# A change to a kernel

A Trainium2 kernel in raw Bass. Each change is traced through the code before it is run; then its result is given, and at the end why.

## The inputs

The reference program's inputs, by name, type and shape:

~~~text
L0_attn_u: float32 [4, 1024, 256]
L0_attn_Wq: float32 [256, 256]
L0_attn_bq: float32 [256]
L0_attn_Wk: float32 [256, 256]
L0_attn_bk: float32 [256]
L0_attn_Wv: float32 [256, 256]
L0_attn_bv: float32 [256]
L0_attn_ssm_k_kernel: float32 [256, 512]
L0_attn_ssm_k_D: float32 [256]
L0_attn_ssm_kernel: float32 [32, 512]
L0_attn_D: float32 [32]
L0_attn_Wo: float32 [256, 256]
L0_attn_bo: float32 [256]
L0_ffn_Wr: float32 [256, 8]
L0_ffn_W1: float32 [8, 256, 1024]
L0_ffn_W2: float32 [8, 1024, 256]
L0_c: float32 [4, 256]
L0_wmod: float32 [256, 1536]
~~~

## The kernel

This version passes the check below. Parts that the changes do not touch are left out, as marked.

~~~python
from contextlib import ExitStack, contextmanager
import numpy as np
import concourse.bass as bass
from concourse import mybir
ALU = mybir.AluOpType
ACT = mybir.ActivationFunctionType
AX = mybir.AxisListType
F32 = mybir.dt.float32
I32 = mybir.dt.int32
U32 = mybir.dt.uint32
F32R = mybir.dt.float32r
P = 128
B, L, D = 4, 1024, 256
TB = L // P
TILES = B * TB
DC = D // P
# ... lines 17 to 31 left out
E, F, TOPK = 8, 1024, 2
TOKENS = B * L
CAP = -(-TOKENS * TOPK * 5 // (4 * E))
SLOTS = E * CAP
FC = F // P
BLOCKS = CAP // P
NB = (4, 3, 3)
GROUPS = len(NB)
# ... lines 40 to 42 left out
PAIRS = (E - 2) // 2
WIDE = 3 * D + E
ROW = 2 * D + E
OUT_ROWS = TOKENS + CAP
LISTS = E * BLOCKS
# ... lines 48 to 58 left out
BITS = 30
LOGIT_BANK = (2, 2, 0, 1)
# ... lines 61 to 65 left out
def constants():
# ... lines 67 to 73 left out
    token = (np.arange(B)[None, None, :] * L + np.arange(TB)[None, :, None] * P + p[:, None, None]).reshape(P, TILES)
# ... lines 75 to 77 left out
    return {
# ... lines 79 to 83 left out
        "group_before": (same & (p[:, None] < p[None, :])).astype(np.float32),
        "digit_int": np.tile(np.append(4 ** np.arange(BITS // 2 - 1, -1, -1)[:, None] * np.arange(1, 4), [0, 0, 0]).astype(np.int32), (P, 1)),
        "expert_id": np.tile(np.arange(E, dtype=np.float32), (P, 1)),
        "slot_base": ((p // 16) * CAP).astype(np.float32)[:, None],
# ... lines 88 to 92 left out
    def link(self, instruction):
        self.n += 1
        instruction.then_inc(self.sem, 1)
        self.eng.wait_ge(self.sem, self.base + self.n)
# ... lines 97 to 104 left out
def adaln_block(nc, u, w_qkv, b_all, k_taps, kD, ssm, sD, w_out, Wr, W1, W2, cT, wmod, K, out):
    with ExitStack() as ctx:
        def sb(name, shape, dt=F32):
            return ctx.enter_context(nc.sbuf_tensor(name, shape, dt))
        def sem(name):
            return ctx.enter_context(nc.semaphore(name))
        qkv = sb("qkv", [P, TILES, WIDE])
        qkv_at = nc.sbuf_base - 4 * TILES * WIDE
        arena = sb("arena", [P, ARENA])
        arena_at = nc.sbuf_base - 4 * ARENA
        qkv_r = nc.alloc_sbuf_tensor_at("qkv_rounded", [P, TILES, WIDE], F32R, offset=qkv_at)
        arena_r = nc.alloc_sbuf_tensor_at("arena_rounded", [P, ARENA], F32R, offset=arena_at)
        ps = ctx.enter_context(nc.psum_tensor("ps", [P, 8, BANK], F32))
# ... lines 118 to 120 left out
        def parts_at(name, starts, shape):
            return [nc.alloc_sbuf_tensor_at(f"{name}_{part}", shape, F32R, offset=arena_at + 4 * start)
# ... lines 123 to 154 left out
        kv_buf = [region(R1 + 2048 * i, 2048).rearrange("p (t j i) -> p t j i", t=TILES, i=NJ) for i in range(2)]
        kv_parts = [parts(f"kv{i}", FT + 4096 * i, [P, 2048]) for i in range(2)]
        toep_raw = [region(start, TOEP) for start in (KK0 + 3328, MA0 + 2 * TOEP)]
        toep_parts = [parts(f"toep{i}", start, [P, TOEP]) for i, start in enumerate((KK0, MA0))]
        qy = [region(T0 + 512 * g, 512).rearrange("p (t j i) -> p t j i", t=2 * B, i=NJ) for g in range(4)]
        mod_d = region(R2, 4096).rearrange("p (b m d) -> p b m d", b=B, m=4)
        x_again = [region(FT + 2048 * i, 2048).rearrange("p (t d) -> p t d", t=TB) for i in range(2)]
        yT = region(IT, 2048).rearrange("p (c t) -> p c t", c=DC)
        h2T = [region(start, 2048).rearrange("p (c t) -> p c t", c=DC) for start in (R1, R1 + 2048, IT + 2048, IT)]
        wo_gated = region(KK0, 4 * DC * D).rearrange("p (b c n) -> p b c n", b=B, c=DC)
# ... lines 165 to 171 stand in the diff
        is_gt = region(T0 + 256, 256)
        is_eq = region(T0 + 512, 256)
        scan = region(T0 + 768, 256)
        rank = region(T0 + 1024, 256)
        keep = region(T0 + 1280, 256)
        ones_l = region(T0 + 1536, 256)
        junk = [region(T0 + start, 256) for start in (1792, 3072, 3328)]
        picked = region(T0 + 2048, 256).rearrange("p (t e) -> p t e", t=TILES)
        top_i = region(T0 + 2304, 256).bitcast(U32).rearrange("p (t e) -> p t e", t=TILES)
        gate_cols = region(T0 + 2816, 256).rearrange("p (r e b q) -> p r e b q", r=2, e=E, b=B)
        row_max, row_sum = (region(T0 + 2560 + TILES * i, TILES) for i in range(2))
        chosen = region(T0 + 2048, 512).rearrange("p (r t e) -> p r t e", r=2, t=TILES)
# ... lines 184 to 186 left out
        table = region(T0 + 3584, P + 2 * LISTS + TILES)
        lane, block_id, code, trash = (table[:, lo:hi] for lo, hi in (
            (0, P), (P, P + LISTS), (P + LISTS, P + LISTS + TILES), (P + LISTS + TILES, P + 2 * LISTS + TILES)))
# ... lines 190 to 192 left out
        code_0 = arena_r[:, KK0:KK0 + TILES * BLOCKS].rearrange("p (t n) -> p t n", n=BLOCKS)
        code_of = [arena_r[:, start:start + TILES * REST].rearrange("p (t n) -> p t n", n=REST)
                   for start in (KK0 + TILES * BLOCKS, IT)]
# ... lines 196 to 203 left out
        gate_rows, x_rows, prob_rows = (qkv[:, 16:16 + BLOCKS, lo:hi] for lo, hi in ((D, 2 * D), (2 * D, 3 * D), (3 * D, WIDE)))
        turned_marks = [region(R2 + 768 + 1024 * i, P) for i in range(2)]
        ident = sb("ident_sb", [P, P])
        group_ones = sb("group_ones_sb", [P, P])
        group_before = sb("group_before_sb", [P, P])
        sign = sb("sign_sb", [P, 2])
        eps = sb("eps", [P, 1])
        unread = sb("unread", [P, 1])
        c_sb = sb("c_sb", [P, DC, B])
        c_exp = sb("c_exp", [P, DC, B])
        siluT = sb("siluT", [P, DC, B])
        modT = sb("modT", [P, 4, DC, B])
        stats = sb("stats", [P, TB, 6])
        mean_var = sb("mean_var", [P, TB, 2])
        std = sb("std", [P, TB])
        shift = sb("shift", [P, TB])
        wr_sb = sb("wr_sb", [P, DC, E])
        sD_sb = sb("sD_sb", [HEADS, 1])
        digit_int = sb("digit_int_sb", [P, 3 * BITS // 2 + 3], I32)
        reached = sb("reached", [P, 3])
        expert_id = sb("expert_id_sb", [P, E])
        slot_base = sb("slot_base_sb", [P, 1])
        theta = sb("theta", [P, 1], I32)
        base = sb("base", [P, 3], I32)
        cand = sb("cand", [P, 3], I32)
# ... lines 229 to 236 stand in the diff
        chain_v, chain_g = sem("vector_chain"), sem("gpsimd_chain")
        idle_set, x_half_in, var_half, std_half, shift_half, h_half, wmod_late_in = (
            sem(n) for n in ("idle_set", "x_half_in", "var_half", "std_half", "shift_half", "h_half", "wmod_late_in"))
        consts_in, c_in, w_qkv_in, kk_in, kD_in, ssm_in, wmod_in, bias_in, dft_in, idft_in = (
            sem(n) for n in ("consts_in", "c_in", "w_qkv_in", "kk_in", "kD_in", "ssm_in", "wmod_in",
                             "bias_in", "dft_in", "idft_in"))
        eps_set, exp_c, siluT_ready, modT_psum, modT_ready, mod_psum, mod_read, mod_ready, mod_out = (
            sem(n) for n in ("eps_set", "exp_c", "siluT_ready", "modT_psum", "modT_ready", "mod_psum", "mod_read",
# ... lines 245 to 268 left out
        shift_ready, norm2_ready, h2_psum, h2_ready, h2T_psum, h2T_ready, logit_psum, logit_ready = (
            sem(n) for n in ("shift_ready", "norm2_ready", "h2_psum", "h2_ready", "h2T_psum", "h2T_ready",
                             "logit_psum", "logit_ready"))
        ones_ready = sem("ones_ready")
        centred, exp_done, gate_ready, gateT_psum, count_ready, count_psum, slots_ready, slotT_psum = (
            sem(n) for n in ("centred", "exp_done", "gate_ready", "gateT_psum", "count_ready",
                             "count_psum", "slots_ready", "slotT_psum"))
# ... lines 276 to 289 left out
        def rows_of(b, lo, hi):
            return tile_view[:, :, bass.ds(b, 1), lo:hi].rearrange("p t o n -> p t (o n)")
        def mod_of(table, b, m, shape):
            return table[:, bass.ds(b, 1), m, :].to_broadcast(shape)
# ... lines 294 to 311 left out
        def join_parities(dst, src):
            even, odd = (parity_tiles(src, o) for o in range(2))
            nc.vector.tensor_tensor(dst[:, 0:JR // 2], even, odd, ALU.add)
            return nc.vector.tensor_tensor(dst[:, JR // 2:JR], even, odd, ALU.subtract)
# ... lines 316 to 321 left out
        def turned_half(link):
            nc.vector.scalar_tensor_tensor(s_re[:, :, 1], s_im[:, :, 0], sign[:, 1:2], s_re[:, :, 1], ALU.mult, ALU.add)
            link(nc.vector.scalar_tensor_tensor(s_im[:, :, 1], s_re[:, :, 0], sign[:, 0:1], s_im[:, :, 1], ALU.mult, ALU.add))
        def taps_of(unit):
            return (part[:, :, columns(unit)].unsqueeze(2).to_broadcast([P, JR, 2, COLS]) for part in (kk_real, kk_imag))
        def real_products(link, unit):
            k_re, k_im = taps_of(unit)
            nc.vector.tensor_tensor(t0, k_re, s_re, ALU.mult)
            link(nc.vector.tensor_tensor(t1, k_im, s_im, ALU.mult))
        def real_difference(link):
            link(nc.vector.tensor_tensor(t0, t0, t1, ALU.subtract))
        def imaginary_products(link, unit):
            k_re, k_im = taps_of(unit)
            nc.vector.tensor_tensor(t1, k_re, s_im, ALU.mult)
            link(nc.vector.tensor_tensor(s_re, k_im, s_re, ALU.mult))
        def imaginary_sum(link):
            link(nc.vector.tensor_tensor(s_im, t1, s_re, ALU.add))
        def folded_product(dve, link, unit):
            if unit >= 3:
                dve.wait_ge(conv_psum, CT * (unit - 2))
            for parity, op in enumerate((ALU.add, ALU.subtract)):
# ... lines 343 to 359 left out
        def _(sp):
# ... lines 361 to 368 left out
            sp.dma_start(bias, b_all.to_broadcast([P, 4 * D])).then_inc(bias_in, 16)
# ... lines 370 to 375 left out
            for dst, name in ((sign, "sign"), (group_ones, "group_ones"),
                              (group_before, "group_before"), (digit_int, "digit_int"),
                              (expert_id, "expert_id"),
                              (slot_base, "slot_base")):
                sp.dma_start(dst[:], K[name]).then_inc(consts_in, 16)
            sp.dma_start(wr_sb[:], Wr.rearrange("(c p) e -> p c e", p=P)).then_inc(consts_in, 16)
# ... lines 382 to 395 left out
            for unit in range(UNITS):
                e = slice(2 * D + columns(unit).start, 2 * D + columns(unit).stop)
                for parity in range(2):
                    sp.wait_ge(conv_ready, CT * unit + CT + (parity + 1) * CT // 2)
                    for half in range(2):
                        sp.dma_start(tile_view[parity::2, half::2, unit // 2, e],
                                     k_stage[half * P // 2:(half + 1) * P // 2, parity::2, columns(unit)]).then_inc(k_turned[unit % 2], 16)
# ... lines 403 to 406 left out
            for h in range(HEADS):
# ... lines 408 to 410 left out
                if h == 1:
                    sp.dma_start(woT, w_out.rearrange("(c p) n -> p c n", p=P)).then_inc(wo_in, 16)
                    for b in range(B):
                        sp.dma_start(mod_d[:, b].rearrange("p m d -> p (m d)"),
                                     mod_dram[b:b + 1, :].to_broadcast([P, 4 * D])).then_inc(mod_d_in, 16)
                if h == 3:
                    sp.wait_ge(mod_d_in, 16 * B)
                if 4 <= h < 4 + B:
                    sp.dma_start(row_tiles[h - 4, :, :, 0:D],
                                 mod_d[:, h - 4, 3:4, :].to_broadcast(ALL)).then_inc(gates_out, 16)
# ... lines 421 to 446 left out
            for e in range(2, E):
# ... lines 448 to 450 left out
        def _(pool):
# ... lines 452 to 457 left out
            nc.gpsimd.tensor_tensor(ssm_pad[0:HEADS, TOEP - 1:TOEP], ssm_pad[0:HEADS, TOEP - 1:TOEP], sD_sb[:],
                                    ALU.add).then_inc(ssm_ready, 2)
            pool.wait_ge(w_qkv_high, 1)
            nc.gpsimd.tensor_tensor(wqkv_parts[0][1][:], wqkvT[:, 0], wqkv_parts[0][0][:].bitcast(F32),
                                    ALU.subtract).then_inc(w_qkv_low, 1)
            for b in range(B):
                for g in range(4):
                    high, low = (hT_parts[b % 2][a][:, g % 2, g // 2 * BANK:(g // 2 + 1) * BANK] for a in range(2))
                    pool.wait_ge(hT_high, 4 * b + g + 1)
                    nc.gpsimd.tensor_tensor(low, h_full[g % 2], high.bitcast(F32), ALU.subtract).then_inc(hT_low, 1)
                    if b == 0 and g == 1:
                        pool.wait_ge(kk_in, 16)
                        pool.wait_ge(kD_in, 16)
                        nc.gpsimd.tensor_tensor(kkT[0:1, 0, :], kkT[0:1, 0, :], kD_row[0:1, :], ALU.add).then_inc(kkT_ready, 1)
            with pool.Fori(0, HEADS // 2) as hh:
                for s in range(2):
                    h = hh * 2 + s
                    pool.wait_ge(toep_high, h + 1)
                    nc.gpsimd.tensor_tensor(toep_parts[s][1][:], backwards(toep_raw[s]), toep_parts[s][0][:].bitcast(F32),
                                            ALU.subtract).then_inc(toep_low, 1)
                    for g in range(4):
                        pool.wait_ge(kv_high, 4 * h + g + 1)
                        quarter = slice(512 * g, 512 * g + 512)
                        nc.gpsimd.tensor_tensor(kv_parts[s][1][:, quarter], kv_flat[s][:, quarter],
                                                kv_parts[s][0][:, quarter].bitcast(F32), ALU.subtract).then_inc(kv_low, 1)
            def weights_low(e, pieces):
                q = e % 2
                for piece in pieces:
                    pool.wait_ge(w_high, PIECES * e + piece + 1)
                    nc.gpsimd.tensor_tensor(w_piece(q, 1, piece), raw_piece(q, piece), w_piece(q, 0, piece).bitcast(F32),
                                            ALU.subtract).then_inc(w_low, 1)
# ... lines 489 to 494 left out
            def add_rows(e, g):
                for j in range(FIRST_BLOCK[g], FIRST_BLOCK[g] + NB[g]):
# ... lines 497 to 501 left out
                    nc.gpsimd.indirect_dma_start(
                        out[:, :], bass.IndirectOffsetOnAxis(ap=to_row[:, column:column + 1], axis=0),
                        y_sb[column % RING], None, compute_op=ALU.add).then_inc(added[column % RING], 16)
# ... lines 505 to 511 left out
            for e in range(E):
                for g in range(GROUPS):
                    if e + 1 < E:
                        weights_low(e + 1, (PIECES_OF if e else PIECES_OF_FIRST)[g])
                    add_rows(e, g)
                    if e + 1 < E:
# ... lines 518 to 524 left out
        def _(act):
# ... lines 526 to 537 left out
            def normalize_x(b):
                act.wait_ge(var_ready, b + 1)
                first = TB // 2 if b == 0 else 0
                nc.scalar.activation(std[:, first:TB], mean_var[:, first:TB, 1], ACT.Sqrt, bias=eps[:]).then_inc(std_ready, 1)
                act.wait_ge(x_shift_ready, b + 1)
                scaled_rows(b, range(first, TB)).then_inc(h_ready, 1)
            def h_high(b, pieces=range(4)):
                for g in pieces:
                    half, dc = g // 2, g % 2
                    act.wait_ge(h_full_ready, 4 * b + g + 1)
                    copy(hT_parts[b % 2][0][:, dc, half * BANK:(half + 1) * BANK], h_full[g % 2]).then_inc(hT_high, 1)
# ... lines 549 to 561 left out
            for half in range(2):
                act.wait_ge(kk_spec_psum, half + 1)
                nc.scalar.activation(kk_parity[:, 1024 * half:1024 * half + 1024],
                                     ps[:, 2 * half:2 * half + 2].rearrange("p a n -> p (a n)"),
# ... lines 566 to 605 left out
            def normalize(b):
# ... lines 607 to 609 left out
                for half in range(2):
                    for t in range(half * TB // 2, (half + 1) * TB // 2):
                        last = nc.scalar.activation(tile_view[:, t, b, 2 * D:3 * D], tile_view[:, t, b, D:2 * D], ACT.Identity,
                                                    scale=std[:, t:t + 1], bias=shift[:, t:t + 1])
                    last.then_inc(norm2_ready, 1)
            def h2_turned(b):
                for g in range(4):
                    half, dc = g // 2, g % 2
                    act.wait_ge(h2T_psum, 4 * b + g + 1)
                    nc.scalar.activation(h2T[b][:, dc, half * BANK:(half + 1) * BANK], ps[:, 2 + g % 2], ACT.Identity,
# ... lines 620 to 626 stand in the diff
                    act.wait_ge(h2_psum, 4 * b + m + 1)
                    copy(tile_view[:, 2 * m:2 * m + 2, b, 2 * D:3 * D],
                         ps[:, 6 + m % 2].rearrange("p (t d) -> p t d", t=2)).then_inc(h2_ready, 1)
            act.wait_ge(consts_in, 16 * 7)
            copy(group_ones_r, group_ones[:]).then_inc(ones_ready, 1)
            y_turned(0)
            y_turned(1)
            normalize(0)
            for b in range(B):
# ... lines 636 to 652 left out
            for k, width in enumerate((BLOCKS, REST)):
                act.wait_ge(mark_psum, k + 1)
                copy(turned_marks[k][0:width, :], ps[0:width, 4 + k, 0:P]).then_inc(mark_copied, 1)
# ... lines 656 to 659 left out
            def groups(pair, ks):
                for k in ks:
                    e, g, n, kb, local = at(pair, k)
                    width = NB[g] * P
                    for f in range(FC):
                        act.wait_ge(hid_psum, FC * n + f + 1)
                        nc.scalar.activation(hid_parts[0][:, BANK * f:BANK * f + width], ps[:, f % 4, 0:width],
# ... lines 667 to 688 left out
        def _(dve):
            chain = Chain(dve, chain_v)
            link = chain.link
            def tt(o, a, b_, op):
                return nc.vector.tensor_tensor(o, a, b_, op)
# ... lines 694 to 700 left out
            def finish_stats(b):
                if b >= 1:
                    dve.wait_ge(h_ready, b)
                first = TB // 2 if b == 0 else 0
                for t in range(first, TB):
# ... lines 706 to 708 left out
                link(nc.vector.reciprocal(std[:, first:TB], std[:, first:TB]))
                dve.wait_ge(var_ready, b + 1)
                nc.vector.scalar_tensor_tensor(shift[:, first:TB], mean_var[:, first:TB, 0], -1.0, std[:, first:TB],
                                               ALU.mult, ALU.mult).then_inc(x_shift_ready, 1)
                dve.wait_ge(x_shift_ready, b + 1)
            def first_half_stats():
# ... lines 715 to 722 left out
                link(nc.vector.reciprocal(std[:, 0:TB // 2], std[:, 0:TB // 2]))
                dve.wait_ge(var_half, 1)
                nc.vector.scalar_tensor_tensor(shift[:, 0:TB // 2], mean_var[:, 0:TB // 2, 0], -1.0, std[:, 0:TB // 2],
                                               ALU.mult, ALU.mult).then_inc(shift_half, 1)
                dve.wait_ge(shift_half, 1)
            def h_rows(b, pieces=range(4)):
                for g in pieces:
# ... lines 730 to 733 left out
                    nc.vector.tensor_scalar(h_full[g % 2], ps[:, g], modT[:, 2, dc, b:b + 1], modT[:, 0, dc, b:b + 1],
                                            ALU.mult, ALU.add).then_inc(h_full_ready, 1)
            def clamp(m):
                v = mod_row[0:B, m * D:(m + 1) * D]
                link(nc.vector.tensor_scalar(clamp_b[0:B, :], v, -1.0, None, ALU.mult))
                nc.vector.tensor_scalar(clamp_a[0:B, :], v, 0.0, 2.0, ALU.is_ge, ALU.mult)
                link(tt(clamp_b[0:B, :], clamp_b[0:B, :], v, ALU.max))
                nc.vector.tensor_scalar_max(clamp_b[0:B, :], clamp_b[0:B, :], 0.25)
                link(nc.vector.tensor_scalar_add(clamp_a[0:B, :], clamp_a[0:B, :], -1.0))
                link(tt(v, clamp_a[0:B, :], clamp_b[0:B, :], ALU.mult))
# ... lines 744 to 752 left out
            def taps_joined():
# ... lines 754 to 756 left out
                for dst, part in ((kk_real, real), (kk_imag, imag)):
                    last = join_parities(dst.unsqueeze(2), kk_parity_view[:, part])
                link(last)
                dve.sem_inc(taps_ready, 1)
            def qkv_rows(b, t):
                dve.wait_ge(qkv_psum, TB * b + t + 1)
                bank = 4 + 2 * (t % 2)
                tt(qkv[:, t * B + b, 0:3 * D], ps[:, bank:bank + 2].rearrange("p a n -> p (a n)")[:, 0:3 * D], bias[:, 0:3 * D],
                   ALU.add).then_inc(qkv_ready, 1)
# ... lines 766 to 804 left out
            link(nc.vector.reciprocal(c_exp[:], c_exp[:]))
            tt(siluT[:], c_sb[:], c_exp[:], ALU.mult).then_inc(siluT_ready, 1)
# ... lines 807 to 817 left out
            tt(wqkv_parts[1][1][:], wqkvT[:, 1], wqkv_parts[1][0][:].bitcast(F32), ALU.subtract).then_inc(w_qkv_low, 1)
# ... lines 819 to 863 left out
            def first_products(h, b):
                k_i = tile_view[:, :, b, h * NJ + 2 * D:(h + 1) * NJ + 2 * D].unsqueeze(2).to_broadcast([P, TB, NJ, NJ])
                v_j = tile_view[:, :, b, h * NJ + D:(h + 1) * NJ + D].unsqueeze(3).to_broadcast([P, TB, NJ, NJ])
                return tt(kv_buf[h][:, b::B], k_i, v_j, ALU.mult)
            def products(h, s):
                for g in range(4):
                    tiles = slice(8 * g, 8 * g + 8)
                    k_i = qkv[:, tiles, bass.ds(h * NJ + 2 * D, NJ)].unsqueeze(2).to_broadcast([P, 8, NJ, NJ])
                    v_j = qkv[:, tiles, bass.ds(h * NJ + D, NJ)].unsqueeze(3).to_broadcast([P, 8, NJ, NJ])
                    tt(kv_buf[s][:, tiles], k_i, v_j, ALU.mult).then_inc(kv_ready, 1)
            def gate_and_sum(h, s):
                for g in range(4):
                    tiles = slice(8 * g, 8 * g + 8)
                    q_i = qkv[:, tiles, bass.ds(h * NJ, NJ)].unsqueeze(2).to_broadcast([P, 8, NJ, NJ])
                    dve.wait_ge(mix_psum, 4 * h + g + 6)
                    tt(qy[g], ps[:, 4 * s + g].rearrange("p (t j i) -> p t j i", t=8, i=NJ), q_i,
                       ALU.mult).then_inc(mix_read, 1)
                    dve.wait_ge(mix_read, 4 * h + g + 1 + 8)
                    dve.sem_inc(waited, 1)
                    nc.vector.tensor_reduce(qkv[:, tiles, bass.ds(h * NJ, NJ)],
                                            qy[g], AX.X, ALU.add).then_inc(head_summed, 1)
# ... lines 885 to 899 left out
            tt(bo_gated, bias[:, 3 * D:4 * D].unsqueeze(1).to_broadcast([P, B, D]), mod_d[:, :, 0, :], ALU.mult).then_inc(bo_ready, 1)
            gate_and_sum(HEADS - 2, 0)
            for b in range(B):
                tt(wo_gated[:, b], woT, mod_d[:, b, 0:1, :].to_broadcast([P, DC, D]), ALU.mult).then_inc(wo_ready, 1)
            gate_and_sum(HEADS - 1, 1)
            def add_bias(b):
                dve.wait_ge(bo_ready, 1)
                dve.wait_ge(x_again_in[b % 2], 16 * (b // 2 + 1))
                tt(x_again[b % 2], x_again[b % 2], bo_gated[:, b:b + 1, :].to_broadcast(ALL), ALU.add).then_inc(x_ready, 1)
            def residual(b):
# ... lines 910 to 912 left out
                tt(rows_of(b, D, 2 * D), att, x_again[b % 2], ALU.add).then_inc(x2_ready, 1)
# ... lines 914 to 919 left out
                for t in range(TB):
                    last = nc.vector.bn_aggr(mean_var[:, t, :], stats[:, t, :])
                last.then_inc(var2_ready, 1)
                dve.wait_ge(std2_ready, b + 1)
                link(nc.vector.reciprocal(std[:], std[:]))
                dve.wait_ge(var2_ready, b + 1)
                nc.vector.scalar_tensor_tensor(shift[:], mean_var[:, :, 0], -1.0, std[:], ALU.mult, ALU.mult).then_inc(shift_ready, 1)
                dve.wait_ge(shift_ready, b + 1)
# ... lines 928 to 952 stand in the diff
                for which, op in ((lower, ALU.min), (total, ALU.max)):
                    last = tt(which, index[:, :, 0], index[:, :, 1], op)
                link(last)
                for which, mask in ((lower, first), (total, second)):
                    last = tt(of_row(mask, b), ids, which.unsqueeze(2).to_broadcast(ROUTES), ALU.is_equal)
# ... lines 958 to 967 stand in the diff
            residual(0)
            residual(1)
            for b in range(B):
                if b == B - 1:
                    choose_experts(b - 1)
                if b + 2 < B:
                    add_bias(b + 2)
                centre_logits(b)
# ... lines 976 to 979 left out
            nc.vector.tensor_copy(count[:, 3:4], eps[:])
            nc.vector.memset(theta[:], 0)
            nc.vector.memset(ones_l, 1.0)
# ... lines 983 to 985 left out
            link(nc.vector.tensor_copy(gate_l, ps[:, 0, 0:256]))
            with chain.loop(BITS // 2 // ROUNDS, 4 * ROUNDS) as turn:
                for i in range(ROUNDS):
                    n = turn * ROUNDS + i
                    link(tt(cand[:], base[:], accepted[:].to_broadcast([P, 3]), ALU.bitwise_or))
                    for d in range(3):
                        last = nc.vector.tensor_scalar(junk[d], gate_l, cand[:, d:d + 1].bitcast(F32), None, ALU.is_ge, ALU.add,
                                                       accum_out=count[:, d:d + 1])
                    last.then_inc(count_ready, 1)
                    link(tt(theta[:], theta[:], accepted[:], ALU.bitwise_or))
                    tt(base[:], theta[:].to_broadcast([P, 3]), digit_int[:, bass.ds(n * 3 + 3, 3)], ALU.bitwise_or)
                    dve.wait_ge(count_psum, n + 1)
                    link(nc.vector.scalar_tensor_tensor(reached[:], ps[:, 1, 0:3], float(CAP), cand[:].bitcast(F32),
                                                        ALU.is_ge, ALU.mult))
# ... lines 1000 to 1022 stand in the diff
                src = ps[:, 2, par * P:(par + 1) * P].rearrange("p (e b q) -> p q b e", e=E, b=B)
                last = nc.vector.tensor_copy(dst, src)
            link(last)
            link(tt(chosen, slot_t.unsqueeze(1).to_broadcast([P, 2, TILES, E]), both, ALU.mult))
            link(nc.vector.tensor_reduce(slot, chosen, AX.X, ALU.add))
            link(nc.vector.tensor_scalar(slot_hi, slot, 1.0 / P, -(P + 1) / 2 / P, ALU.mult, ALU.add))
            link(nc.vector.tensor_scalar_add(slot_hi, slot_hi, MAGIC))
            link(nc.vector.tensor_scalar_add(slot_hi, slot_hi, -MAGIC))
            link(nc.vector.scalar_tensor_tensor(slot_lo, slot_hi, -float(P), slot, ALU.mult, ALU.add))
            dve.wait_ge(table_in, 16)
            def mark_codes(dst, r, lo, hi):
                shape = [P, TILES, hi - lo]
                link(tt(dst, block_id[:, lo:hi].unsqueeze(1).to_broadcast(shape), slot_hi[:, r].unsqueeze(2).to_broadcast(shape),
                        ALU.is_equal))
                tt(dst, dst.bitcast(F32), code.unsqueeze(2).to_broadcast(shape), ALU.mult).then_inc(codes_ready, 1)
            def mark_lanes(r, c):
                if r:
                    dst, shape = lane_second[:, 4 * c:4 * c + 4], [P, 4, 2, P]
                    lanes = lane.unsqueeze(1).unsqueeze(1).to_broadcast(shape)
                    slots = slot_lo[:, 1, 8 * c:8 * c + 8].rearrange("p (t o) -> p t o", o=2).unsqueeze(3).to_broadcast(shape)
                else:
                    dst, shape = lane_first[:, 8 * c:8 * c + 8], [P, 8, P]
                    lanes = lane.unsqueeze(1).to_broadcast(shape)
                    slots = slot_lo[:, 0, 8 * c:8 * c + 8].unsqueeze(2).to_broadcast(shape)
                tt(dst, lanes, slots, ALU.is_equal).then_inc(lanes_ready, 1)
            def row_numbers(v, lo, hi):
                late, none = after_half[:, lo:hi], unused[:, lo:hi]
                nc.vector.tensor_scalar(late, v, 0.0, -1.0, ALU.is_gt, ALU.mult)
                link(nc.vector.scalar_tensor_tensor(none, v, 0.0, trash[:, lo:hi], ALU.is_equal, ALU.mult))
                nc.vector.scalar_tensor_tensor(from_row[:, lo:hi], v, float(HALF_ROWS), late, ALU.add, ALU.add).then_inc(from_ready, 1)
                link(tt(none, none, late, ALU.add))
                nc.vector.scalar_tensor_tensor(to_row[:, lo:hi], v, float(HALF_ROWS), none, ALU.add, ALU.add).then_inc(to_ready, 1)
            def weights_low(pieces):
                for piece in pieces:
                    dve.wait_ge(w_high, piece + 1)
                    tt(w_piece(0, 1, piece), raw_piece(0, piece), w_piece(0, 0, piece).bitcast(F32), ALU.subtract).then_inc(w_low, 1)
# ... lines 1059 to 1070 left out
            def turned(n):
                for dc in range(DC):
                    dve.wait_ge(xeT_high, DC * n + dc + 1)
                    tt(xeT_parts[1][dc], ps[:, 6 + dc], xeT_parts[0][dc].bitcast(F32), ALU.subtract).then_inc(xeT_low, 1)
            def second_choices():
                mark_codes(code_of[1], 1, BLOCKS, LISTS)
            def rest_of_rows():
                dve.wait_ge(code_psum, 3)
                dve.wait_ge(rest_copied, 1)
                link(tt(code_rest[:, 0:REST], code_rest[:, 0:REST], ps[:, 3, 0:REST], ALU.add))
                row_numbers(code_rest[:, 0:REST], BLOCKS, LISTS)
            def groups(pair, ks):
                for k in ks:
                    e, g, n, kb, local = at(pair, k)
                    width = NB[g] * P
                    for f in range(FC):
                        dve.wait_ge(hid_high, FC * n + f + 1)
                        nc.vector.scalar_tensor_tensor(hid_parts[1][:, BANK * f:BANK * f + width], ps[:, f % 4, 0:width], 0.0,
                                                       hid_parts[0][:, BANK * f:BANK * f + width].bitcast(F32),
                                                       ALU.max, ALU.subtract).then_inc(hid_low, 1)
# ... lines 1091 to 1094 left out
                    for t in range(NB[g]):
                        i, block = (local + t) % RING, FIRST_BLOCK[g] + t
                        dve.wait_ge(ye_part, kb + t + 1)
                        nc.vector.scalar_tensor_tensor(y_sb[i], ps[:, 4 + (local + t) % 2, 0:D], prob_rows[:, block, bass.ds(e, 1)],
                                                       y_sb[i], ALU.mult, ALU.add).then_inc(ye_sum, 1)
                        dve.wait_ge(ye_sum, kb + t + 1)
                        tt(y_sb[i], y_sb[i], gate_rows[:, block], ALU.mult).then_inc(ye_ready, 1)
# ... lines 1102 to 1109 left out
        def _(pe):
            mm, transpose = nc.tensor.matmul, nc.tensor.transpose
            pe.wait_ge(idle_set, 1)
            for _ in range(5):
                mm(ps[:, 7, :], idle[:, 0:P], idle, start=True, stop=True)
            pe.wait_ge(siluT_ready, 1)
            pe.wait_ge(wmod_in, 16)
            def modulation_columns(i, w, lo):
                for dc in range(DC):
                    for c in range(DC):
                        last = mm(modT_ps[:, i, dc], w[:, c, lo + dc * P:lo + (dc + 1) * P], siluT[:, c, :],
# ... lines 1121 to 1124 left out
            def late_modulation():
# ... lines 1126 to 1129 left out
                for a in range(2):
                    for c in range(DC):
                        last = mm(ps[0:B, 1 + a, :], siluT[:, c, :], wmod_b[:, c, a * BANK:(a + 1) * BANK],
                                  start=c == 0, stop=c == DC - 1)
                    last.then_inc(mod_psum, 1)
            def taps_spectrum():
# ... lines 1136 to 1138 left out
                for j in range(JP):
                    for parity in range(2):
                        for c in range(parity, CT, 2):
                            last = mm(ps[:, j, parity * D:(parity + 1) * D], dft[:, c, j * P:(j + 1) * P], kkT[:, c, :],
# ... lines 1143 to 1145 left out
            def h_transposes(b, pieces=range(4)):
# ... lines 1147 to 1154 left out
                for g in pieces:
                    half, dc = g // 2, g % 2
                    if b >= 1:
                        pe.wait_ge(h_full_ready, 4 * (b - 1) + g + 1)
                    for t in range(4):
                        last = transpose(ps[:, g, t * P:(t + 1) * P],
                                         x_buf[b % 2][:, half * 4 + t, dc * P:(dc + 1) * P], ident[:])
                    last.then_inc(hT_psum, 1)
            def qkv_products(b, tiles):
                pe.wait_ge(hT_low, 4 * b + 2 * (tiles[0] // (TB // 2)) + 2)
                for tb in tiles:
                    bank = 4 + 2 * (tb % 2)
                    if b >= 1 or tb >= 2:
                        pe.wait_ge(qkv_ready, TB * b + tb - 1)
                    in_order = slice(tb * P, (tb + 1) * P)
                    every_other = slice(tb // 2 * 2 * P + tb % 2, tb // 2 * 2 * P + 2 * P, 2)
                    for lo, hi, times in ((0, 512, in_order), (512, 768, every_other)):
                        for dc in range(DC):
                            for i, (a, x) in enumerate(PASSES):
                                last = mm(ps[:, bank + lo // BANK, 0:hi - lo], hT_parts[b % 2][a][:, dc, times],
                                          wqkv_parts[dc][x][:, lo:hi], start=dc == 0 and i == 0, stop=dc == DC - 1 and i == 2)
# ... lines 1176 to 1179 left out
            for _ in range(FILL_FIRST):
                mm(ps[:, 7, :], idle[:, 0:P], idle, start=True, stop=True)
            pe.wait_ge(w_qkv_low, 2)
            def forward(unit):
# ... lines 1184 to 1186 left out
                for j in range(JP):
                    pe.wait_ge(spec_ready, JP * unit + j + 1)
                    for parity in range(2):
                        for c in range(parity, CT, 2):
                            e = slice(2 * D + columns(unit).start, 2 * D + columns(unit).stop)
                            halves = tile_view[:, c::CT, b, e]
                            last = mm(ps[:, j, parity * D:(parity + 1) * D].rearrange("p (h e) -> p h e", h=2),
                                      dft[:, c, j * P:(j + 1) * P], halves, start=c == parity, stop=c == CT - 2 + parity)
                    last.then_inc(spec_psum, 1)
            def inverse(unit):
                pe.wait_ge(qkv_ready, TB * B)
                for i, c in enumerate(BY_PARITY):
# ... lines 1199 to 1201 left out
                    for j in range(JP):
                        last = mm(ps[:, 4 + c, 0:D].rearrange("p (h e) -> p h e", h=2), idft[:, j, c * P:(c + 1) * P],
# ... lines 1204 to 1235 left out
            for _ in range(FILL_HEADS):
                mm(ps[:, 0, 0:P], group_ones[:], ident[:], start=True, stop=True)
            with pe.Fori(0, HEADS // 2) as hh:
                for s in range(2):
                    h = hh * 2 + s
                    pe.wait_ge(toep_low, h + 1)
                    for g in range(4):
# ... lines 1243 to 1245 left out
                        for o in range(OFFS):
                            lo = max(2 * g, o)
                            if lo <= 2 * g + 1:
                                steps.append((o, lo))
                        for n, (o, lo) in enumerate(steps):
                            cnt = (2 * g + 2 - lo) * B
                            src = slice((lo - o) * B * 64, (lo - o) * B * 64 + cnt * 64)
                            for i, (a, x) in enumerate(PASSES):
                                last = mm(ps[:, 4 * s + g, (lo - 2 * g) * B * 64:BANK],
# ... lines 1255 to 1257 left out
            def y_transposes(b):
                for g in range(4):
# ... lines 1260 to 1264 left out
                    for t in range(4):
                        tb = (g % 2) * 4 + t
                        last = transpose(ps[:, g % 2, t * P:(t + 1) * P],
                                         tile_view[:, tb, b, (g // 2) * P:(g // 2 + 1) * P], ident[:])
                    last.then_inc(yT_psum, 1)
            def attention_out(b):
                pe.wait_ge(yT_ready, 4 * b + 4)
                pe.wait_ge(wo_ready, b + 1)
                if b >= 1:
                    pe.wait_ge(x2_ready, b)
                else:
                    pe.wait_ge(mix_read, 4 * HEADS + 8)
                for tb in range(TB):
                    for cc in range(DC):
                        last = mm(ps[:, 4 + tb // 2, (tb % 2) * D:(tb % 2 + 1) * D], yT[:, cc, tb * P:(tb + 1) * P],
                                  wo_gated[:, b, cc, :], start=cc == 0, stop=cc == DC - 1)
                last.then_inc(attn_psum, 1)
            def h2_transposes(b):
                if 1 <= b < B - 1:
                    pe.wait_ge(logit_ready, b)
                for g in range(4):
                    half, dc = g // 2, g % 2
                    if dc == 0:
                        pe.wait_ge(norm2_ready, 2 * b + half + 1)
                    if g >= 2:
                        pe.wait_ge(h2T_ready, 4 * b + g - 1)
                    for t in range(4):
                        last = transpose(ps[:, 2 + g % 2, t * P:(t + 1) * P],
# ... lines 1293 to 1303 stand in the diff
                y_transposes(b)
                attention_out(b)
            for b in range(B):
                h2_transposes(b)
                if b + 2 < B:
                    y_transposes(b + 2)
                router(b)
                if b + 2 < B:
                    attention_out(b + 2)
            pe.wait_ge(gate_ready, B)
            for par in range(2):
                cols = gate_cols[:, par].rearrange("p e b q -> p (e b q)")
                last = transpose(ps[:, 0, par * P:(par + 1) * P], cols, ident[:])
            last.then_inc(gateT_psum, 1)
            def rows_back(n):
# ... lines 1319 to 1321 left out
                for t in range(2):
                    for dc in range(DC):
                        last = transpose(ps[:, 6 + m % 2, t * D + dc * P:t * D + (dc + 1) * P],
                                         h2T[b][:, dc, (2 * m + t) * P:(2 * m + t + 1) * P], ident[:])
                last.then_inc(h2_psum, 1)
            rows_back(0)
            pe.wait_ge(ones_ready, 1)
            for i in range(BITS // 2):
                pe.wait_ge(count_ready, i + 1)
# ... lines 1331 to 1340 stand in the diff
            last.then_inc(slotT_psum, 1)
            def mark_rows(bank, codes, lanes, width, by_chunk):
                for t in range(TILES):
                    if by_chunk and t % 8 == 0:
                        pe.wait_ge(lanes_ready, t // 8 + 1)
                    end = mm(ps[:, bank, 0:width], lanes(t), codes[:, t], start=t == 0, stop=t == TILES - 1)
                end.then_inc(code_psum, 1)
            def mark_rows_turned(k, bank, codes, width, by_chunk):
                for t in range(TILES):
                    if by_chunk and t % 8 == 0:
                        pe.wait_ge(lanes_ready, t // 8 + 1)
                    end = mm(ps[0:width, bank, 0:P], codes[:, t], lane_first[:, t], start=t == 0, stop=t == TILES - 1)
                end.then_inc(mark_psum, 1)
                pe.wait_ge(mark_copied, k + 1)
                transpose(ps[:, bank, 2 * P:2 * P + width], turned_marks[k][0:width, :], ident[0:width, 0:width]).then_inc(code_psum, 1)
# ... lines 1356 to 1368 left out
            def groups(pair, ks):
                for k in ks:
                    e, g, n, kb, local = at(pair, k)
                    q, width = k // GROUPS % 2, NB[g] * P
# ... lines 1373 to 1375 left out
                    for f in range(FC):
# ... lines 1377 to 1380 left out
                        for dc in range(DC):
                            for i, (a, x) in enumerate(PASSES):
                                last = mm(ps[:, f % 4, 0:width], w1_parts[q][a][:, dc * F + f * P:dc * F + (f + 1) * P],
                                          xeT_parts[x][dc][:, 0:width],
# ... lines 1385 to 1390 left out
                    for t in range(NB[g]):
                        bank = 4 + (local + t) % 2
                        if ks is not FIRST or local + t >= 2:
                            pe.wait_ge(ye_sum, kb + t - 1)
                        for f in range(FC):
# ... lines 1396 to 1398 left out
                            mm(ps[:, bank].rearrange("p (a d) -> p a d", a=2), high, w2_parts[q][:, :, f], start=f == 0, stop=False)
                            last = mm(ps[:, bank, 0:D], low, w2_parts[q][:, 0, f], start=False, stop=f == FC - 1)
# ... lines 1401 to 1444 left out
~~~

## The check

Each version is built for the chip and then run in the instruction-level simulator with its race detector on. The run must end, and the outputs must be finite and agree with the reference within bounds. A version can fail by a data race, a semaphore race, a deadlock, NaN or inf, wrong values, a read of memory that it has not written, or a refusal by the build. The simulator fills memory that was never written with NaN and refuses most reads of bytes that still belong to an earlier tile.

## Change 1, to the kernel above

~~~diff
--- before.py
+++ after.py
@@ -165,7 +165,7 @@
         bo_gated = region(T0 + 3072, B * D).rearrange("p (b n) -> p b n", b=B)
         group_ones_r = arena_r[:, KK0 + 3968:KK0 + 3968 + P]
         routing = region(MA0, 2048).rearrange("p (a t e) -> p a t e", a=8, t=TILES)
-        logits, _, top_v, top_f, first, second, routed, slot_t = (routing[:, a] for a in range(8))
+        logits, centred_l, top_v, top_f, first, second, routed, slot_t = (routing[:, a] for a in range(8))
         both = routing[:, 4:6]
         probs = qkv[:, :, 3 * D:WIDE]
         gate_l = region(T0, 256)
@@ -229,8 +229,9 @@
         accepted = sb("accepted", [P, 1], I32)
         count = sb("count", [P, 4], F32R)
         need = sb("need", [P, 1])
-        row_total = sb("row_total", [P, 1])
-        before = sb("before", [P, 1])
+        before = sb("before", [P, 2])
+        row_counts = sb("row_counts", [P, 2])
+        limit = sb("limit", [P, 1])
         mod_dram = nc.dram_tensor("mod_scratch", [B, 4 * D], F32)
         ssm_dram = nc.dram_tensor("ssm_scratch", [HEADS, PAD], F32)
         row_dram = nc.dram_tensor("row_scratch", [TOKENS, ROW], F32)
@@ -620,7 +621,7 @@
                                          scale=modT[:, 3, dc, b:b + 1], bias=modT[:, 1, dc, b:b + 1]).then_inc(h2T_ready, 1)
             def exponentials(b):
                 act.wait_ge(centred, b + 1)
-                of_row = [v.rearrange("p (t b) e -> p t b e", b=B)[:, :, b] for v in (probs, logits)]
+                of_row = [v.rearrange("p (t b) e -> p t b e", b=B)[:, :, b] for v in (probs, centred_l)]
                 nc.scalar.activation(*of_row, ACT.Exp).then_inc(exp_done, 1)
             def h2_rows(b):
                 for m in range(4):
@@ -928,25 +929,32 @@
             def of_row(v, b):
                 return v.rearrange("p (t b) e -> p t b e", b=B)[:, :, b] if len(v.shape) == 3 else v.rearrange("p (t b) -> p t b", b=B)[:, :, b]
             ROUTES = [P, TB, E]
+            def logits_in(b, bank, lo, hi, n):
+                dve.wait_ge(logit_psum, n)
+                nc.vector.tensor_copy(of_row(logits, b)[:, lo:hi], ps[:, bank, lo * E:hi * E].rearrange(
+                    "p (t e) -> p t e", e=E)).then_inc(logit_ready, 1)
+                dve.wait_ge(logit_ready, n)
+                for t in range(lo * B + b, hi * B, B):
+                    last = nc.vector.max(top_v[:, t, :], logits[:, t, :])
+                link(last)
+            def top_two(b, lo, hi):
+                for t in range(lo * B + b, hi * B, B):
+                    last = nc.vector.max_index(top_i[:, t, :], top_v[:, t, :], logits[:, t, :])
+                return last
             def centre_logits(b):
-                row, greatest = of_row(logits, b), of_row(row_max, b)
-                dve.wait_ge(logit_psum, b + 1)
-                nc.vector.tensor_copy(row, ps[:, LOGIT_BANK[b], 0:TB * E].rearrange("p (t e) -> p t e", t=TB)).then_inc(logit_ready, 1)
-                dve.wait_ge(logit_ready, b + 1)
-                link(nc.vector.tensor_reduce(greatest, row, AX.X, ALU.max))
-                tt(row, row, greatest.unsqueeze(2).to_broadcast(ROUTES), ALU.subtract).then_inc(centred, 1)
+                first_of_rest = 0
+                if b == B - 1:
+                    first_of_rest = TB // 2
+                    logits_in(b, LOGIT_BANK[b], 0, TB // 2, B)
+                    top_two(b, 0, TB // 2)
+                    logits_in(b, LOGIT_BANK[B - 2], TB // 2, TB, B + 1)
+                else:
+                    logits_in(b, LOGIT_BANK[b], 0, TB, b + 1)
+                tt(of_row(centred_l, b), of_row(logits, b), of_row(top_v, b)[:, :, 0:1].to_broadcast(ROUTES),
+                   ALU.subtract).then_inc(centred, 1)
+                link(top_two(b, first_of_rest, TB))
             def choose_experts(b):
                 prob, total, lower = of_row(probs, b), of_row(row_sum, b), of_row(row_max, b)
-                dve.wait_ge(exp_done, b + 1)
-                link(nc.vector.tensor_reduce(total, prob, AX.X, ALU.add))
-                link(nc.vector.reciprocal(total, total))
-                link(tt(prob, prob, total.unsqueeze(2).to_broadcast(ROUTES), ALU.mult))
-                for t in range(b, TILES, B):
-                    last = nc.vector.max(top_v[:, t, :], probs[:, t, :])
-                link(last)
-                for t in range(b, TILES, B):
-                    last = nc.vector.max_index(top_i[:, t, :], top_v[:, t, :], probs[:, t, :])
-                link(last)
                 index = of_row(top_f, b)
                 link(nc.vector.tensor_copy(index, of_row(top_i, b)))
                 ids = expert_id[:].unsqueeze(1).to_broadcast(ROUTES)
@@ -958,10 +966,14 @@
                 link(last)
                 gate, mark = of_row(picked, b), of_row(routed, b)
                 link(tt(mark, of_row(first, b), of_row(second, b), ALU.add))
+                dve.wait_ge(exp_done, b + 1)
+                link(nc.vector.tensor_reduce(total, prob, AX.X, ALU.add))
+                link(nc.vector.reciprocal(total, total))
+                link(tt(prob, prob, total.unsqueeze(2).to_broadcast(ROUTES), ALU.mult))
                 link(tt(gate, prob, mark, ALU.mult))
-                link(nc.vector.tensor_scalar_add(mark, mark, -1.0))
                 for r in range(2):
-                    last = tt(gate_cols[:, r, :, b].rearrange("p e q -> p q e"), gate[:, r::2], mark[:, r::2], ALU.add)
+                    last = nc.vector.scalar_tensor_tensor(gate_cols[:, r, :, b].rearrange("p e q -> p q e"), mark[:, r::2], -1.0,
+                                                          gate[:, r::2], ALU.add, ALU.add)
                 last.then_inc(gate_ready, 1)
             add_bias(0)
             add_bias(1)
@@ -1000,23 +1012,21 @@
                     link(nc.vector.tensor_reduce(accepted[:].bitcast(F32), reached[:], AX.X, ALU.max))
             link(tt(theta[:], theta[:], accepted[:], ALU.bitwise_or))
             th = theta[:].bitcast(F32)
-            nc.vector.tensor_scalar(is_gt, gate_l, th, None, ALU.is_gt, ALU.add,
-                                    accum_out=count[:, 0:1]).then_inc(count_ready, 1)
-            link(nc.vector.tensor_scalar(is_eq, gate_l, th, None, ALU.is_equal, ALU.add, accum_out=row_total[:]))
+            nc.vector.tensor_scalar(is_gt, gate_l, th, None, ALU.is_gt, ALU.add, accum_out=row_counts[:, 0:1])
+            link(nc.vector.tensor_scalar(is_eq, gate_l, th, None, ALU.is_equal, ALU.add, accum_out=row_counts[:, 1:2]))
+            link(nc.vector.tensor_copy(count[:, 0:1], row_counts[:, 0:1]))
+            nc.vector.tensor_scalar_add(limit[:], slot_base[:], float(CAP)).then_inc(count_ready, 1)
+            dve.wait_ge(count_ready, BITS // 2 + 1)
+            nc.vector.tensor_tensor_scan(scan, ones_l, is_gt, 0.0, ALU.mult, ALU.add)
+            link(nc.vector.tensor_tensor_scan(keep, ones_l, is_eq, 0.0, ALU.mult, ALU.add))
             dve.wait_ge(count_psum, BITS // 2 + 1)
-            link(nc.vector.tensor_scalar(need[:], ps[:, 1, 0:1], -1.0, float(CAP), ALU.mult, ALU.add))
-            nc.vector.tensor_tensor_scan(scan, ones_l, is_eq, 0.0, ALU.mult, ALU.add).then_inc(count_ready, 1)
-            dve.wait_ge(count_ready, BITS // 2 + 2)
-            dve.wait_ge(count_psum, BITS // 2 + 2)
-            link(nc.vector.tensor_copy(before[:], ps[:, 1, 0:1]))
-            link(nc.vector.scalar_tensor_tensor(rank, scan, before[:], is_eq, ALU.add, ALU.subtract))
-            link(nc.vector.scalar_tensor_tensor(rank, rank, need[:], is_eq, ALU.is_lt, ALU.mult))
-            link(tt(keep, is_gt, rank, ALU.add))
-            link(nc.vector.tensor_tensor_scan(scan, ones_l, keep, 0.0, ALU.mult, ALU.add))
-            nc.vector.tensor_copy(row_total[:], scan[:, 255:256]).then_inc(count_ready, 1)
-            dve.wait_ge(count_psum, BITS // 2 + 3)
-            link(nc.vector.tensor_scalar(before[:], ps[:, 1, 0:1], slot_base[:], None, ALU.add))
-            nc.vector.scalar_tensor_tensor(rank, scan, before[:], keep, ALU.add, ALU.mult).then_inc(slots_ready, 1)
+            link(nc.vector.tensor_scalar(before[:], ps[:, 1, 4:6], slot_base[:], None, ALU.add))
+            nc.vector.tensor_copy(need[:], ps[:, 1, 0:1])
+            link(nc.vector.scalar_tensor_tensor(rank, scan, before[:, 0:1], is_gt, ALU.add, ALU.mult))
+            link(tt(before[:, 1:2], before[:, 1:2], need[:], ALU.add))
+            link(nc.vector.scalar_tensor_tensor(keep, keep, before[:, 1:2], is_eq, ALU.add, ALU.mult))
+            link(nc.vector.scalar_tensor_tensor(keep, keep, limit[:], keep, ALU.is_le, ALU.mult))
+            tt(rank, rank, keep, ALU.add).then_inc(slots_ready, 1)
             dve.wait_ge(slotT_psum, 1)
             for par in range(2):
                 dst = slot_t.rearrange("p (q r b) e -> p q r b e", r=2, b=B)[:, :, par]
@@ -1293,11 +1303,16 @@
                                          tile_view[:, half * 4 + t, b, 2 * D + dc * P:2 * D + (dc + 1) * P], ident[:])
                     last.then_inc(h2T_psum, 1)
             def router(b):
+                bank = LOGIT_BANK[b]
                 for tb in range(TB):
                     if tb % 4 == 0:
                         pe.wait_ge(h2T_ready, 4 * b + tb // 2 + 2)
+                    if b == B - 1 and tb == TB // 2:
+                        last.then_inc(logit_psum, 1)
+                        bank = LOGIT_BANK[B - 2]
+                        pe.wait_ge(logit_ready, B - 1)
                     for cc in range(DC):
-                        last = mm(ps[:, LOGIT_BANK[b], tb * E:(tb + 1) * E], h2T[b][:, cc, tb * P:(tb + 1) * P], wr_sb[:, cc, :],
+                        last = mm(ps[:, bank, tb * E:(tb + 1) * E], h2T[b][:, cc, tb * P:(tb + 1) * P], wr_sb[:, cc, :],
                                   start=cc == 0, stop=cc == DC - 1)
                 last.then_inc(logit_psum, 1)
             for b in range(2):
@@ -1331,10 +1346,8 @@
                 mm(ps[:, 1, 0:4], group_ones_r, count[:], start=True, stop=True).then_inc(count_psum, 1)
                 rows_back(i + 1)
             pe.wait_ge(count_ready, BITS // 2 + 1)
-            mm(ps[:, 1, 0:4], group_ones_r, count[:], start=True, stop=True).then_inc(count_psum, 1)
-            for n in (2, 3):
-                pe.wait_ge(count_ready, BITS // 2 + n)
-                mm(ps[:, 1, 0:1], group_before[:], row_total[:], start=True, stop=True).then_inc(count_psum, 1)
+            mm(ps[:, 1, 0:4], group_ones_r, count[:], start=True, stop=True)
+            mm(ps[:, 1, 4:6], group_before[:], row_counts[:], start=True, stop=True).then_inc(count_psum, 1)
             pe.wait_ge(slots_ready, 1)
             for par in range(2):
                 last = transpose(ps[:, 2, par * P:(par + 1) * P], rank[:, par * P:(par + 1) * P], ident[:])
~~~

### Trace

1. Hunks in order.
- H1: `routing[:, 1]` is named `centred_l`.
- H2: `row_total` goes; `before` becomes [P,2]; new `row_counts` [P,2] and `limit` [P,1].
- H3: ACT's Exp reads `centred_l` and writes `probs`.
- H4: new `logits_in` and `top_two`. Max and max_index run on raw `logits`. Batch 3 is split over banks 1 and 0; `logit_psum` and `logit_ready` reach 5.
- H5: softmax normalisation moves later; `gate_cols` is written by one `scalar_tensor_tensor`.
- H6: slot numbering rewritten; touches `count_ready`, `count_psum`, `scan`, `keep`, `rank`, `need`, bank 1 columns 0:6.
- H7: `router(3)` switches to `LOGIT_BANK[2]` = bank 0 at tb=4.
- H8: the final matmuls go to `ps[:,1,0:4]` and `ps[:,1,4:6]` with one increment.

2. Router semaphores. PE increments `logit_psum` to 1, 2, 3 for b=0..2, to 4 at b=3, tb=4 (attached to tb=3's last matmul), and to 5 at the end. DVE waits n=1,2,3, then B=4, then B+1=5, and `logit_ready` follows the same values. `h2_transposes` waits `logit_ready >= b` only for b=1,2, which keeps its meaning. PE's new wait `logit_ready >= 3` needs the copy in `centre_logits(2)`, which needs `logit_psum` 3 from `router(2)`, earlier on PE. No cycle appears in the printed lines.

3. Banks. Does the second half of `router(3)` overwrite bank 0 while DVE reads it? Batch 2's logits lie in bank 0, and `pe.wait_ge(logit_ready, B - 1)` follows their copy. Bank 0's other users in this phase are `y_transposes` (banks 0,1), last run as `y_transposes(3)` in iteration b=1. `attention_out(3)` waits `yT_ready >= 16` before `router(2)`, so those reads are done. DVE reads bank 1 columns 0:32 while PE writes bank 0 columns 32:64, so the banks differ. DVE then reads `ps[:, 0, 32:64]` after `logit_psum` 5, matching `tb*E` for tb=4..7. The gate transposes into bank 0 wait `gate_ready >= 4`, which comes from `choose_experts(3)`, behind the linked copy. The next write of bank 1 is the search matmul, behind `count_ready`.

4. Tile indices. `range(lo*B+b, hi*B, B)` for b=3, lo=0, hi=4 gives 3,7,11,15; for lo=4, hi=8 it gives 19,23,27,31; for b=0, 0..8 it gives 0,4,..,28. These agree with `of_row(...)[:, lo:hi]`, where tile = t*B+b.

5. Same-engine ordering in H4. The Trainium skill, "VectorE: DVE Perf Modes", warns that a read after a write on DVE needs a semaphore. Copy to max: `dve.wait_ge(logit_ready, n)`. Max to max_index and to the subtract: `link(last)`. The unlinked `top_two(3,0,4)` writes `top_i` tiles 3..15; its reader is `tensor_copy(index, of_row(top_i, b))`, behind two later links. Does a link cover earlier unmarked instructions? The Trainium skill, "PSUM — Partial Sum Buffer", calls the DVE queue strict FIFO; the kernel's `link(last)` after a loop of writers rests on that order throughout. The subtract writes `centred_l` batch b and increments `centred`, which ACT waits for at b+1.

6. First writer of `centred_l`. All 8 tiles of batch b are written by the subtract before Exp reads them. The slice lies in `routing` at MA0, whose earlier tenant is `toep_parts[1]` (TOEP's size is left out). PE's reads of it ended before `mix_psum` counts that `gate_and_sum(HEADS - 1, 1)` waits for on DVE, so the write is ordered.

7. Values of routing. Softmax preserves order, so the top two logits are the top two probabilities, and `top_v[:,:,0]` is the maximum. `lower` (`row_max`) and `total` (`row_sum`) first hold min and max index, are consumed by the linked `is_equal`, and `total` is then rewritten by the reduce after `exp_done >= b+1`. `(mark + -1) + gate` equals the old `gate + (mark-1)`. Do calls interfere, given top_i is now filled in `centre_logits`? Each batch uses its own tiles, and `choose_experts(2)` precedes `centre_logits(3)` and follows `centre_logits(2)`. The other calls are left out (lines 976 to 979). `top_i` (T0+2304) is now written earlier; `qy` shares T0, and its last access is the reduce in `gate_and_sum`, far earlier on DVE. `bo_gated` at T0+3072 is beyond it.

8. Search counters. The loop leaves `count_ready` = `count_psum` = 15. The new code adds one each: 16 from the `limit` instruction, and 16 from the second matmul. PE waits `count_ready >= 16`, DVE waits `count_psum >= 16`. The removed waits (17, 18) go together with their increments on both engines. `row_counts` and `count[:,0:1]` are linked before the `limit` instruction, so PE's reads are ordered. The earlier PE read of `count` finished at `count_psum` 15, waited in the last round.

9. Two `start=True` matmuls in bank 1. The Trainium skill, "PSUM — Partial Sum Buffer", states that `first_mm` clears bits and not data, and that matmuls complete in program order. Neither output accumulates afterwards, so columns 0:4 survive and the single increment covers both. The last DVE read of bank 1 (`reached`) is linked before. The second matmul is fp32 by fp32 with width 2; `count` is F32R and already takes a `tensor_copy` of F32 at `count[:, 3:4]`.

10. DVE neighbours in H6. Scans read `is_gt` and `is_eq` after links; the link on the second scan closes `scan` and `keep`. `before` is linked. `need` is unlinked but followed by the linked `rank` instruction before its read. `tt(before[:,1:2], ...)` writes column 1 after the linked reader of column 0. `limit` is covered by `dve.wait_ge(count_ready, 16)`. All operands start at partition 0, with one PSUM input at most, and pointer scalars are F32.

11. Slot values. With G the group total of `is_gt`, greater tokens get base + before_gt + inclusive scan = base+1..base+G. Equal tokens get base + before_eq + G + scan, kept when `<= base + CAP`. The old rule kept exclusive rank < CAP-G, which is inclusive rank + G <= CAP: the same set. Is G <= CAP? Theta is the greatest value with count >= CAP, so G < CAP; where none qualifies theta is 0 and G < CAP again, with unrouted entries at -1 not equal to 0. Slots stay 1-based and unique. Only their order changes, and the printed consumers decode token codes by slot, which does not depend on order. Zero entries of `keep` give 0*1 = 0.

12. Weighing. No certain fault was found. The riskiest new access is PE's write to bank 0 in `router(3)`, closed by `pe.wait_ge(logit_ready, B - 1)`; next is the unlinked `need`, closed by the link that follows it. The forecast is a pass.

Verdict before the run: it passes the check (chance of passing: 80 in 100).

### Result

The version passed the check.

## Why change 1 passed

A near version failed with a data race:

~~~text
PsumBankConflict: PSUM bank conflict (core 0): DVE READ(ps) and the earlier PE WRITE(ps) both use PSUM bank 2, partitions 0-31, and nothing orders them: the earlier instruction is PE instruction #2421 and engine DVE is only synchronized with PE instructions through #2413.
Prior Instruction I-5627 :  PE Matmult out=[dt.float32@ps_set+1080:[[4096, 128], [1, 8]]] in=[dt.float32@wr_sb_set+8:[[16, 128], [1, 8]], dt.float32@arena_set+1920:[[27648, 128], [1, 128]]] start_tensor_calc=False stop_tensor_calc=True tile_size=(128, 128) tile_position=(0, 0)  update:S[logit_psum]++1
[cut]
~~~

From that version to this one (the hunks that bear on the fault; one other is left out):

~~~diff
--- before.py
+++ after.py
@@ -930,27 +930,28 @@
                 return v.rearrange("p (t b) e -> p t b e", b=B)[:, :, b] if len(v.shape) == 3 else v.rearrange("p (t b) -> p t b", b=B)[:, :, b]
             ROUTES = [P, TB, E]
-            def tiles_of(b, half):
-                return range((half * TB // 2) * B + b, (half + 1) * TB // 2 * B, B)
-            def logits_in(b, half):
-                row = of_row(logits, b)[:, half * TB // 2:(half + 1) * TB // 2]
-                width = TB // 2 * E
-                dve.wait_ge(logit_psum, 2 * b + half + 1)
-                nc.vector.tensor_copy(row, ps[:, LOGIT_BANK[b], half * width:(half + 1) * width].rearrange(
+            def logits_in(b, bank, lo, hi, n):
+                dve.wait_ge(logit_psum, n)
+                nc.vector.tensor_copy(of_row(logits, b)[:, lo:hi], ps[:, bank, lo * E:hi * E].rearrange(
                     "p (t e) -> p t e", e=E)).then_inc(logit_ready, 1)
-                dve.wait_ge(logit_ready, 2 * b + half + 1)
-                for t in tiles_of(b, half):
+                dve.wait_ge(logit_ready, n)
+                for t in range(lo * B + b, hi * B, B):
                     last = nc.vector.max(top_v[:, t, :], logits[:, t, :])
                 link(last)
-            def top_two(b, half):
-                for t in tiles_of(b, half):
+            def top_two(b, lo, hi):
+                for t in range(lo * B + b, hi * B, B):
                     last = nc.vector.max_index(top_i[:, t, :], top_v[:, t, :], logits[:, t, :])
                 return last
             def centre_logits(b):
-                logits_in(b, 0)
-                top_two(b, 0)
-                logits_in(b, 1)
+                first_of_rest = 0
+                if b == B - 1:
+                    first_of_rest = TB // 2
+                    logits_in(b, LOGIT_BANK[b], 0, TB // 2, B)
+                    top_two(b, 0, TB // 2)
+                    logits_in(b, LOGIT_BANK[B - 2], TB // 2, TB, B + 1)
+                else:
+                    logits_in(b, LOGIT_BANK[b], 0, TB, b + 1)
                 tt(of_row(centred_l, b), of_row(logits, b), of_row(top_v, b)[:, :, 0:1].to_broadcast(ROUTES),
                    ALU.subtract).then_inc(centred, 1)
-                link(top_two(b, 1))
+                link(top_two(b, first_of_rest, TB))
             def choose_experts(b):
                 prob, total, lower = of_row(probs, b), of_row(row_sum, b), of_row(row_max, b)
@@ -1303,12 +1304,16 @@
                     last.then_inc(h2T_psum, 1)
             def router(b):
+                bank = LOGIT_BANK[b]
                 for tb in range(TB):
                     if tb % 4 == 0:
                         pe.wait_ge(h2T_ready, 4 * b + tb // 2 + 2)
+                    if b == B - 1 and tb == TB // 2:
+                        last.then_inc(logit_psum, 1)
+                        bank = LOGIT_BANK[B - 2]
+                        pe.wait_ge(logit_ready, B - 1)
                     for cc in range(DC):
-                        last = mm(ps[:, LOGIT_BANK[b], tb * E:(tb + 1) * E], h2T[b][:, cc, tb * P:(tb + 1) * P], wr_sb[:, cc, :],
+                        last = mm(ps[:, bank, tb * E:(tb + 1) * E], h2T[b][:, cc, tb * P:(tb + 1) * P], wr_sb[:, cc, :],
                                   start=cc == 0, stop=cc == DC - 1)
-                    if tb % 4 == 3:
-                        last.then_inc(logit_psum, 1)
+                last.then_inc(logit_psum, 1)
             for b in range(2):
                 y_transposes(b)
~~~

The exposed place is the early hand-over of router logits. A TensorE write and a VectorE read in one bank and quadrant collide even on disjoint columns, so the guard is per bank.

The near version raised `logit_psum` under `if tb % 4 == 3:` for every batch and kept both halves in `LOGIT_BANK[b]`. DVE could copy columns 0:32 after the first increment while PE still wrote columns 32:64 of that bank. The message fits: bank 2, a matmul with `wr_sb` carrying `logit_psum]++1`, offset 1080 = 2*512 + 56, the columns of tb=7. DVE was synchronized through #2413 against #2421, 8 instructions short, which matches 4 tiles by DC=2 matmuls. The DVE read is not printed; it is likely the half-0 copy of batch 0 or 1, both in bank 2.

Here batches 0 to 2 increment `logit_psum` only after their last matmul. Batch 3 alone is split, and `bank = LOGIT_BANK[B - 2]` sends its second half to bank 0 while DVE reads bank 1. `pe.wait_ge(logit_ready, B - 1)` holds that write until batch 2's copy out of bank 0 has completed; removing it was not run. Nothing was run on a chip.

The trace in hindsight. Step 2's single increment per batch for b=0..2 removes the conflict reported in bank 2, though the step did not tie it to banks. Step 3 decided it for batch 3: "DVE reads bank 1 columns 0:32 while PE writes bank 0 columns 32:64, so the banks differ". Step 12 ranked the `logit_ready` wait as the riskiest point, whereas the near version broke on an early increment with both halves in one bank. Steps 3, 6 and 7 rested partly on left-out lines: the reads that raise `yT_ready`, the size of TOEP, the remaining `choose_experts` calls. Steps 8 and 11 took the search's starting state from left-out lines. The pass settles these for the simulator only.

To carry over. When a change signals part of a matmul output early so that VectorE can start reading, check that the matmuls still to come write a different PSUM bank or quadrant, or wait for VectorE's read, since disjoint columns of one bank and quadrant still collide. Check also that a wait covers that bank's previous reader.
